# A change to a kernel

A Trainium2 kernel in raw Bass. Each change is traced through the code before it is run; then its result is given, and at the end why.

## The inputs

From the reference program:

~~~python
kernel_name = 'mk_perceiver_d1_seqx_r4_dd0b7d'
~~~

The reference program's inputs, by name, type and shape:

~~~text
x: float32 [16, 64, 256]
ctx_1024: float32 [16, 1601, 256]
L0_xattn_Wq: float32 [256, 512]
L0_xattn_Wk: float32 [256, 512]
L0_xattn_Wv: float32 [256, 512]
L0_xattn_Wo: float32 [512, 256]
L0_xattn_bo: float32 [256]
L0_attn_Wq: float32 [256, 256]
L0_attn_bq: float32 [256]
L0_attn_Wk: float32 [256, 256]
L0_attn_bk: float32 [256]
L0_attn_Wv: float32 [256, 256]
L0_attn_bv: float32 [256]
L0_attn_Wo: float32 [256, 256]
L0_attn_bo: float32 [256]
L0_ffn_w_gate: float32 [1024, 256]
L0_ffn_w_up: float32 [1024, 256]
L0_ffn_w_down: float32 [256, 1024]
~~~

## The kernel

This version passes the check below. Parts that the changes do not touch are left out, as marked.

~~~python
from contextlib import ExitStack
import concourse.bass as bass
from concourse import mybir
F32 = mybir.dt.float32
F32R = mybir.dt.float32r
BF16 = mybir.dt.bfloat16
ACT = mybir.ActivationFunctionType
ALU = mybir.AluOpType
AX = mybir.AxisListType
P = 128
BANK = 512
ROUND = 1.5 * 2.0 ** 23
MASKED = -1e30
def perceiver_layer(nc, a, out):
    NB, S, D = a["x"].shape
    M = a["ctx_nat"].shape[1]
    HID = a["xWq"].shape[1]
    DH = 64
    NH = HID // DH
    SCALE = DH ** -0.5
    KD = D // P
    NJ = NH // 2
    NQ = NH * S
    NT = -(-M // P)
    LAST = M - (NT - 1) * P
    NC = -(-M // BANK)
# ... lines 27 to 30 left out
    ROWS = NB * S
    RT = ROWS // P
    EPS = 1e-5
    NG = len(GR)
    NS = NJ * NC
# ... lines 36 to 38 left out
    FT = F // P
    QMAX, QEPS = 127.0, 1e-5
    assert (KD, len(CH), NG, NQ, RT) == (2, NC, 4, BANK, 8) and NC == 4 and NB % 2 == 0
    x_rows = a["x"].rearrange("b s d -> (b s) d").rearrange("(r p) d -> p r d", p=P)
    out_rows = out.rearrange("b s d -> (b s) d").rearrange("(r p) d -> p r d", p=P)
    with ExitStack() as ctx:
        def sb(name, shape, dt=F32):
            return ctx.enter_context(nc.sbuf_tensor(name, shape, dt))
        def sem(name):
            return ctx.enter_context(nc.semaphore(name))
        ps = [ctx.enter_context(nc.psum_tensor(f"bank{i}", [P, BANK], F32)) for i in range(8)]
        score_ps, turn_ps = ps[0:2], ps[2:4]
        acc_ps = (ps[4:6], ps[6:8])
        misc_ps = ps[6:8]
        ident = sb("ident", [P, P])
        ident16 = sb("ident16", [P, P], BF16)
        xs = sb("xs", [P, RT, D])
        heads = sb("heads", [P, NJ, ROWS])
# ... lines 57 to 70 left out
        qs_hi, qs_lo = (t[:, 1, :, :].rearrange("p k (m b r) -> p (k m) b r", m=2, b=2) for t in (acc_hi, acc_lo))
# ... lines 72 to 78 left out
        stats = sb("stats", [P, RT, 6])
        mv = sb("mv", [P, RT, 2])
        veps = sb("veps", [P, RT])
        rstd = sb("rstd", [P, RT])
        nhalf = sb("nhalf", [P, RT])
        prob1 = prob[:, 1, :, :].rearrange("p j m -> p (j m)")
        def xn(r):
            return prob1[:, r * D:(r + 1) * D]
        bo_bc = prob1[:, RT * D + KD * (ROWS + HID):RT * D + KD * (ROWS + HID) + D]
        xnT, wq = (prob1[:, at:at + KD * n].rearrange("p (k r) -> p k r", k=KD)
                   for at, n in ((RT * D, ROWS), (RT * D + KD * ROWS, HID)))
        PW = 2 * P
# ... lines 91 to 95 left out
        causal2 = sb("causal2", [P, 2, S])
        causal = sb("causal", [P, S], BF16)
# ... lines 98 to 100 left out
        w_mean = sb("w_mean", [P, 3])
        w_scale = sb("w_scale", [P, 3])
        hid_k = sb("hid_k", [P, 3])
        prob0 = prob[:, 0, :, :].rearrange("p j m -> p (j m)")
        w_raw = [prob0[:, n * KD * F:(n + 1) * KD * F] for n in range(3)]
        sq_raw = raw_t[:, :, :, :].rearrange("p a k n -> p a (k n)")
        ct_hi_f = ct_hi[:, :, :].rearrange("p k m -> p (k m)")
        ct_lo_f = ct_lo[:, :, :].rearrange("p k m -> p (k m)")
        def parts_at(m, n):
            return tuple(f[:, m:m + n * D].rearrange("p (k d) -> p k d", k=n) for f in (ct_hi_f, ct_lo_f))
        WO1, (AQ, AK, AV, AO) = parts_at(0, NJ), (parts_at(NJ * D + i * KD * D, KD) for i in range(4))
        both = prob[:, :, :, :].rearrange("p t j m -> p t (j m)")
        x_a = both[:, :, 0:D]
        q_sb = both[:, 0, D:D + KD * PW].rearrange("p (t o r) -> p t o r", t=2, o=KD)
        k_sb = both[:, 1, D:D + KD * PW].rearrange("p (t o r) -> p t o r", t=2, o=KD)
        at = D + KD * PW
# ... lines 117 to 123 stand in the diff
        at += D
        xn_f = both[:, :, at:at + D]
# ... lines 126 to 131 stand in the diff
        cn_hi_f = cn_hi[:, :, :].rearrange("p t d -> p (t d)")
        cn_lo_f = cn_lo[:, :, :].rearrange("p t d -> p (t d)")
        def pair_parts(at, n, w):
            return tuple(f[:, at:at + n * w].rearrange("p (k r) -> p k r", k=n) for f in (cn_hi_f, cn_lo_f))
        h_in = pair_parts(0, NJ, PW)
        xT = pair_parts(NJ * PW, KD, PW)
        oT = pair_parts((NJ + KD) * PW, KD, PW)
        raw_n_f = raw_n[:, :, :, :].rearrange("p a t d -> p (a t d)")
        VC = 4 * AD + 2
        v_blk = raw_n_f[:, 0:2 * FT * VC].rearrange("p (t g c) -> p t g c", t=2, g=FT)
        o_sb = raw_n_f[:, 2 * FT * VC:2 * FT * VC + 2 * D].rearrange("p (t d) -> p t d", t=2)
        at = 2 * FT * VC + 2 * D
        bo2_bc = raw_n_f[:, at:at + D]
        hq8 = sq_raw.bitcast(BF16)
# ... lines 146 to 152 left out
        rstd_p = sb("rstd_p", [P, 2, 2])
        spare = sb("spare", [P, 4])
        (amax, aclip, ainv, ascale, a2, c_h, hmax, hraw, habs, hinv, hs0, hscale, out_k) = (
            sb(name, [P, 2]) for name in ("amax", "aclip", "ainv", "ascale", "a2", "c_h", "hmax", "hraw", "habs", "hinv",
# ... lines 157 to 163 stand in the diff
        ld_n = [sem(f"ld_n{i}") for i in range(2)]
        stored = sem("stored")
        ident_ok = sem("ident_ok")
        pads_ok = sem("pads_ok")
        ln_v = sem("ln_v")
        ln_p = sem("ln_p")
        xn_ok = sem("xn_ok")
        xt_ok = sem("xt_ok")
        xt_out = sem("xt_out")
        q_ok = sem("q_ok")
        q_out = sem("q_out")
        qs_hi_ok = sem("qs_hi_ok")
        qs_ok = sem("qs_ok")
# ... lines 177 to 191 left out
        pt_lo_ok = sem("pt_lo_ok")
        pv_ok = sem("pv_ok")
# ... lines 194 to 207 left out
        ld_sq = [sem(f"ld_sq{n}") for n in range(3)]
# ... lines 209 to 212 left out
        sq_hi_ok = sem("sq_hi_ok")
        sq_lo_ok = sem("sq_lo_ok")
        zero_v = sem("zero_v")
        masks_ok = sem("masks_ok")
        causal_ok = sem("causal_ok")
# ... lines 218 to 224 left out
        hidk_ok = sem("hidk_ok")
        bo_ok = sem("bo_ok")
# ... lines 227 to 230 left out
        PAIRS = NB // 2
        def starts(b):
            return isinstance(b, int) and b == 0
# ... lines 234 to 243 left out
        def _(sp):
# ... lines 245 to 248 left out
            def load_n(b, g):
# ... lines 250 to 254 left out
                else:
                    sp.dma_start(raw_n[0:LAST, g % 2, 0, :], a["ctx_nat"][b, lo * P:M, :]).then_inc(ld_n[g % 2], 16)
            def batch(b, more_t, more_n):
                if more_t:
                    for c in (0, 1):
                        sp.wait_ge(t_lo_ok, b * NC + (NC + 3 + c))
                        load_t(b + 2, c)
                sp.wait_ge(n_lo_ok, b * NG + 2)
                load_n(b, 3)
                if more_n:
                    for g in (0, 1):
                        sp.wait_ge(n_lo_ok, b * NG + 3 + g)
                        load_n(b + 1, g)
                if more_t:
                    for c in (2, 3):
                        sp.wait_ge(t_lo_ok, b * NC + (2 * NC - 1 + c))
                        load_t(b + 2, c)
# ... lines 272 to 278 stand in the diff
            sp.dma_start(wkT, a["xWkT"].rearrange("(k p) n -> p k n", p=P)).then_inc(ld_w, 16)
            sp.dma_start(wv, a["xWv"].rearrange("(k p) n -> p k n", p=P)).then_inc(ld_w, 16)
            sp.dma_start(bo_bc, a["xbo"].partition_broadcast(P)).then_inc(ld_w, 16)
            for c in (2, 3):
                sp.wait_ge(t_lo_ok, c - 1)
# ... lines 284 to 286 left out
            for c in range(NC):
                sp.wait_ge(t_lo_ok, NC + c - 1)
                load_t(1, c)
            sp.wait_ge(n_lo_ok, 1)
            load_n(0, 2)
            with sp.Fori(0, NB // 2 - 1) as i:
# ... lines 293 to 320 left out
        def _(pool):
# ... lines 322 to 331 left out
            def split_t(b, c):
                lo, hi = CH[c]
                pool.wait_ge(t_hi_ok, b * NC + c + 1)
                pool.tensor_tensor(ct_lo[:, :, lo:hi], raw_t[:, c % 2, :, 0:hi - lo],
                                   ct_hi[:, :, lo:hi].bitcast(F32), ALU.subtract).then_inc(t_lo_ok, 1)
            def split_n(b, g):
# ... lines 338 to 340 left out
                pool.tensor_tensor(cn_lo[0:n, lo:hi, :], raw_n[0:n, g % 2, 0:hi - lo, :],
                                   cn_hi[0:n, lo:hi, :].bitcast(F32), ALU.subtract).then_inc(n_lo_ok, 1)
            def batch(b, pair, zero, more_t):
                split_n(b, 1)
                split_n(b, 2)
                if zero:
                    pool.wait_ge(ot_ok, pair * 2)
                    for tile in (acc_hi, acc_lo):
                        half = nhalf[:, 0:1].unsqueeze(2).broadcast_to([P, KD, NQ])
                        pool.tensor_tensor(tile[:, 1, :, :], half, half, ALU.subtract).then_inc(zero_q, 1)
                split_n(b, 3)
                if more_t:
                    split_t(b + 2, 0)
                split_n(b + 1, 0)
                if more_t:
# ... lines 356 to 363 stand in the diff
            for c in range(NC):
                split_t(1, c)
            pool.memset(causal2[:, :, :], 0.0).then_inc(masks_ok, 1)
            pool.memset(own[:, :], 1.0).then_inc(masks_ok, 1)
            pool.memset(ones[:, :], 1.0).then_inc(masks_ok, 1)
            pool.wait_ge(masks_ok, 3)
            pool.affine_select(out=causal2[:, :, :], in_=causal2[:, :, :], compare_op=ALU.is_ge, fill=MASKED,
                               base=0, pattern=[[-S, 2], [-1, S]], channel_multiplier=1).then_inc(masks_ok, 1)
            pool.affine_select(out=own[:, :], in_=own[:, :], compare_op=ALU.is_ge, fill=0.0,
                               base=0, pattern=[[-AD, HO]], channel_multiplier=1).then_inc(masks_ok, 1)
            pool.wait_ge(masks_ok, 5)
            pool.affine_select(out=own[:, :], in_=own[:, :], compare_op=ALU.is_ge, fill=0.0,
                               base=AD - 1, pattern=[[AD, HO]], channel_multiplier=-1).then_inc(masks_ok, 1)
            pool.wait_ge(xn_ok, RT)
            pool.wait_ge(ld_w, 48)
            pool.tensor_tensor(xs[:, :, :], xs[:, :, :], bo_bc.unsqueeze(1).broadcast_to([P, RT, D]),
                               ALU.add).then_inc(bo_ok, 1)
# ... lines 381 to 386 left out
            def split_square(n, slot_):
                pool.wait_ge(sq_hi_ok, n + 1)
                pool.tensor_tensor(ct_lo_f[:, n * 4 * D:(n + 1) * 4 * D], sq_raw[:, slot_, :],
                                   ct_hi_f[:, n * 4 * D:(n + 1) * 4 * D].bitcast(F32), ALU.subtract
                                   ).then_inc(sq_lo_ok, 1)
# ... lines 392 to 406 left out
                pool.tensor_tensor(rstd_p[:, n, :], var_p[:, n, :], nhalf[:, 0:2], ALU.pow).then_inc(T["rstd" + stage], 1)
# ... lines 408 to 423 left out
        def _(act):
            def split_t(b, c, scored):
                lo, hi = CH[c]
                if scored:
                    act.wait_ge(score_ok, b * NS + (NS // 2 + 2 * (c + 1) - NS))
                act.wait_ge(ld_t[c % 2], (b * 2 + (c // 2 + 1)) * 16)
                act.activation(ct_hi[:, :, lo:hi], raw_t[:, c % 2, :, 0:hi - lo], ACT.Copy).then_inc(t_hi_ok, 1)
            def split_n(b, g, read):
                lo, hi = GR[g]
                n = cols(hi - 1)
                if read:
                    act.wait_ge(pv_ok, b * NT + (hi - NT))
                act.wait_ge(ld_n[g % 2], (b * 2 + (g // 2 + 1)) * 16)
                act.activation(cn_hi[0:n, lo:hi, :], raw_n[0:n, g % 2, 0:hi - lo, :], ACT.Copy).then_inc(n_hi_ok, 1)
# ... lines 438 to 441 left out
            def split_qp(pair, g):
                m, k = g // KD, g % KD
                act.wait_ge(qp_ok, pair * NG_Q + (g + 1))
                act.activation(qp_hi[:, :, k, 2 * m * P:2 * (m + 1) * P].rearrange("p b (j r) -> p j b r", j=2),
                               pair_ps[g % 2], ACT.Copy).then_inc(qp_hi_ok, 1)
            def split_acc(b, par):
                act.wait_ge(pv_ok, b * NT + NT)
                for k in range(KD):
                    act.activation(acc_hi[:, par, k, :], acc_ps[par][k][:, :], ACT.Copy).then_inc(acc_hi_ok, 1)
# ... lines 451 to 465 stand in the diff
                        split_n(b, (t + 1) // 2, False)
                    if t == 5:
                        split_n(b, 3, False)
                    if more_n and t in (4, 5, 8, 9):
                        exps(b + 1, 1 - par, t % 4 + t // 8 * 2)
                    if more_t and t == 5:
                        split_t(b + 2, 0, True)
                    if more_n and t == 6:
                        split_n(b + 1, 0, True)
                    if more_t and t in (6, 7, 8):
# ... lines 476 to 496 stand in the diff
                split_qp(0, g)
# ... lines 498 to 526 stand in the diff
            def split_x(p):
                act.wait_ge(T["xt"], p + 1)
                act.activation(xT[0], a_ps[1][:, :].rearrange("p (k r) -> p k r", k=KD), ACT.Copy).then_inc(T["xt_hi"], 1)
            def take_qk(p):
                for name, o_sb_, bank, bias, scale in (("k", k_sb, 0, bias_qkv[:, 1, :], 1.0),
# ... lines 532 to 536 left out
                    if name == "k":
                        act.wait_ge(T["k_sb"], p * 2 + 2)
                        for h in range(ACT_HEADS):
                            act.activation(k_blk[:, :, :, h, :], keys, ACT.Copy, scale=own[:, h:h + 1]
# ... lines 541 to 566 left out
            def round_hidden(p):
                act.wait_ge(T["hscale"], p + 1)
                for t in range(2):
                    act.activation(hid[:, t, :], hid[:, t, :], ACT.Copy, bias=ROUND, scale=hscale[:, t:t + 1]
# ... lines 571 to 575 left out
                                   bias=bias_qkv[:, 2, k:k + 1], scale=1.0).then_inc(T["ot_hi"], 1)
            def take_hq(p):
                for t in range(2):
                    act.wait_ge(T["ht"], p * 2 + (t + 1))
                    act.activation(hqT[:, t, :], f_ps[2 * t][:, :].bitcast(BF16), ACT.Copy).then_inc(T["ht_out"], 1)
# ... lines 581 to 586 stand in the diff
                if pa is not None and not is_last(pa):
                    heads_in(pa + 1)
                if pf is not None:
                    take_gate(pf)
                    square_gate(pf)
                if pa is not None:
                    exp_turn(pa)
                if pf is not None:
                    round_hidden(pf)
                if pa is not None:
                    split_o(pa)
                if pf is not None:
                    take_hq(pf)
# ... lines 600 to 605 left out
        def _(dve):
            def take_scores(b, par, n):
                j, c = group(n)
                lo, hi = CH[c]
                dve.wait_ge(score_ok, b * NS + (n + 1))
                dve.tensor_scalar(prob[:, par, j, lo:hi], score_ps[n % 2][:, 0:hi - lo], SCALE, None,
                                  ALU.mult, ALU.max, accum_out=cmax[:, par, j, c:c + 1]).then_inc(score_out, 1)
            def row_max(b, par, pair):
                dve.wait_ge(score_out, b * NS + (pair + 1) * NS // 2)
                dve.tensor_reduce(nmax[:, par, 2 * pair:2 * pair + 2], cmax[:, par, 2 * pair:2 * pair + 2, :],
                                  AX.X, ALU.max, negate=True).then_inc(nmax_ok, 1)
            def normalise(b, par, j):
                dve.wait_ge(exp_ok, b * NJ + (j + 1))
                dve.reciprocal(rinv[:, par, j:j + 1], rsum[:, par, j:j + 1]).then_inc(rinv_ok, 1)
                dve.wait_ge(rinv_ok, b * NJ + (j + 1))
                dve.tensor_scalar(prob[:, par, j, :], prob[:, par, j, :], rinv[:, par, j:j + 1], None,
                                  ALU.mult).then_inc(prob_ok, 1)
            def split_p(b, par, t):
                s, n = slot(par, t), cols(t)
# ... lines 625 to 641 stand in the diff
                hi, lo = (q[:, :, k, 2 * m * P:2 * (m + 1) * P].rearrange("p b (j r) -> p j b r", j=2)
                          for q in (qp_hi, qp_lo))
                dve.wait_ge(qp_hi_ok, pair * NG_Q + (g + 1))
                dve.tensor_tensor(lo, pair_ps[g % 2], hi.bitcast(F32), ALU.subtract).then_inc(qp_lo_ok, 1)
            def split_acc(b, par):
                for k in range(KD):
                    dve.wait_ge(acc_hi_ok, b * KD + (k + 1))
                    dve.tensor_tensor(acc_lo[:, par, k, :], acc_ps[par][k][:, :], acc_hi[:, par, k, :].bitcast(F32),
                                      ALU.subtract).then_inc(acc_lo_ok, 1)
            def take_heads(pair):
                for m in range(2):
                    dve.wait_ge(ot_ok, pair * 2 + (m + 1))
                    for h in range(2):
                        rows = slice(h * DH, (h + 1) * DH)
                        dve.tensor_scalar(heads[rows, 2 * m:2 * m + 2, bass.ds(pair * 2 * S, 2 * S)]
                                          .rearrange("p j (b q) -> p j b q", b=2),
                                          pair_ps[m][rows, :, :, h * S:(h + 1) * S], 1.0, None,
                                          ALU.mult).then_inc(heads_ok, 1)
            def heads_in(p):
                src = heads[:, :, bass.ds(p * PW, PW)]
                dve.wait_ge(T["heads_hi"], p + 1)
# ... lines 663 to 678 stand in the diff
                        for n in (2 * t, 2 * t + 1):
                            if n < NS:
                                take_scores(b + 1, 1 - par, n)
                        if t in (3, 7):
                            row_max(b + 1, 1 - par, t // 4)
                        if t in (5, 6):
                            normalise(b + 1, 1 - par, t - 5)
# ... lines 686 to 695 stand in the diff
                        if t == 11:
                            dve.wait_ge(wsum_ok, 1)
                            dve.tensor_scalar(w_mean[:, :], score_ps[1][:, 0:3], 1.0 / (D * F), QEPS, ALU.mult, ALU.max
# ... lines 699 to 724 stand in the diff
            dve.tensor_copy(ident16[:, :], ident[:, :]).then_inc(ident_ok, 1)
            dve.wait_ge(w_lo_ok, 2)
            for n in range(NS):
# ... lines 728 to 741 stand in the diff
                batch(i * 2 + 2, 0, i + 1, True, True)
            batch(NB - 3, 1, PAIRS - 2, False, False)
            batch(NB - 2, 0, PAIRS - 1, False, True)
            batch(NB - 1, 1, PAIRS - 1, False, False, False)
            split_acc(NB - 1, 1)
            def weights_q(n):
                dve.wait_ge(wround_ok, n + 1)
# ... lines 749 to 768 stand in the diff
                    dve.bn_stats(stats_p[:, n, t, :], x[:, t, :]).then_inc(T["stats" + stage], 1)
                for t in range(2):
                    dve.wait_ge(T["stats" + stage], p * 2 + (t + 1))
                    dve.memset(spare[:, n * 2 + t:n * 2 + t + 1], 0.0)
                    dve.bn_aggr(mv_p[:, n, t, :], stats_p[:, n, t, :]).then_inc(T["mv" + stage], 1)
                dve.wait_ge(T["mv" + stage], p * 2 + 2)
                dve.tensor_scalar(var_p[:, n, :], mv_p[:, n, :, 1], EPS, None, ALU.add).then_inc(T["var" + stage], 1)
            def normalise_rows(n, stage, p, x, xn_):
                dve.wait_ge(T["rstd" + stage], p + 1)
                for t in range(2):
                    dve.tensor_scalar(xn_[:, t, :], x[:, t, :], mv_p[:, n, t, 0:1], rstd_p[:, n, t:t + 1],
                                      ALU.subtract, ALU.mult).then_inc(T["xn" + stage], 1)
# ... lines 781 to 814 left out
            def take_outputs(p):
                for t in range(2):
# ... lines 817 to 821 left out
                    for o in range(2):
                        dve.wait_ge(T["rinv"], p * 4 + (2 * t + o + 1))
                        for b in range(2):
                            rows = slice(b * S, (b + 1) * S)
# ... lines 826 to 865 left out
            def hidden(p):
                for t in range(2):
                    dve.wait_ge(T["relu2"], p * 2 + (t + 1))
                    dve.wait_ge(T["up"], p * 2 + (t + 1))
                    for o in range(2):
                        here = slice(o * BANK, (o + 1) * BANK)
# ... lines 872 to 904 left out
            def step(pa, pf):
# ... lines 906 to 922 left out
                if pf is not None:
                    hidden(pf)
                if pa is not None:
                    take_outputs(pa)
                if pf is not None:
                    quantise_hidden(pf)
                if pa is not None:
                    split_o(pa)
                    if pf is not None:
                        dve.wait_ge(T["kept"], pf + 1)
                    add_attention(pa)
                    statistics(1, "2", pa, x_f)
                    if not is_last(pa):
# ... lines 936 to 942 stand in the diff
            step(RT // 2 - 1, RT // 2 - 2)
            step(None, RT // 2 - 1)
        @block.tensor
# ... lines 946 to 953 stand in the diff
                    for i, (w, q) in enumerate(((wk_hi, qs_hi), (wk_hi, qs_lo), (wk_lo, qs_hi))):
                        last = pe.matmul(pair_ps[g % 2][:, j % 2, :, :], w[:, j, k * P:(k + 1) * P], q[:, j, :, :],
                                         start=(j == 2 * m and i == 0), stop=(i == 2), skip_group_check=True)
                last.then_inc(qp_ok, 1)
            def scores(b, par, pair, n, first):
# ... lines 959 to 961 left out
                if n == 0:
                    pe.wait_ge(qp_lo_ok, pair * NG_Q + NG_Q)
                if n < 2 * NC and n % 2 == 0:
                    pe.wait_ge(t_lo_ok, b * NC + (c + 1))
                if not (first and n < 2):
                    pe.wait_ge(score_out, b * NS + (n - 1))
                o = score_ps[n % 2][:, 0:w]
                parts = ((qp_hi, ct_hi), (qp_hi, ct_lo), (qp_lo, ct_hi))
                for i, (q, c_t) in enumerate(parts):
                    for k in range(KD):
                        last = pe.matmul(o, q[:, par, k, j * P:(j + 1) * P], c_t[:, k, lo:lo + w],
                                         start=(i == 0 and k == 0), stop=(i == 2 and k == KD - 1))
                last.then_inc(score_ok, 1)
            def turn(b, par, t):
                s, n = slot(par, t), cols(t)
                if t == 0:
                    pe.wait_ge(prob_ok, b * NJ + NJ)
                for j in range(NJ):
                    last = pe.transpose(turn_ps[s][0:n, j * P:(j + 1) * P], prob[:, par, j, t * P:t * P + n],
                                        ident[:, :])
                last.then_inc(turn_ok, 1)
            def pv(b, par, t):
# ... lines 984 to 988 left out
                for k in range(KD):
                    parts = ((cn_hi, pt_hi), (cn_hi, pt_lo), (cn_lo, pt_hi))
                    for i, (c_n, p_t) in enumerate(parts):
                        last = pe.matmul(acc_ps[par][k][:, :], c_n[0:n, t, k * P:(k + 1) * P], p_t[0:n, s, :],
                                         start=(t == 0 and i == 0), stop=(t == NT - 1 and i == 2),
                                         skip_group_check=True)
                last.then_inc(pv_ok, 1)
            def head_outputs(pair):
                pe.wait_ge(acc_lo_ok, pair * 2 * KD + 2 * KD)
                for j in range(NJ):
                    for i, (w, s) in enumerate(((wv_hi, acc_hi), (wv_hi, acc_lo), (wv_lo, acc_hi))):
                        for k in range(KD):
                            last = pe.matmul(pair_ps[j // 2][:, j % 2, :, :], w[:, k, j * P:(j + 1) * P],
                                             s[:, :, k, j * P:(j + 1) * P], start=(j % 2 == 0 and i == 0 and k == 0),
                                             stop=(i == 2 and k == KD - 1), skip_group_check=True)
                    if j % 2 == 1:
# ... lines 1005 to 1014 stand in the diff
                        pe.wait_ge(heads_ok, pair * 4)
# ... lines 1016 to 1021 stand in the diff
                    if after and t == 2:
                        head_outputs(pair - 1)
                    if fold and t >= NT - 1 - NG_Q and t < NT - 1:
                        if after and t == NT - 1 - NG_Q:
                            pe.wait_ge(heads_ok, pair * 4)
                        fold_q(pair + 1, t - (NT - 1 - NG_Q))
                    if not more_n and t == 10:
                        pe.wait_ge(wabs_ok, 3)
                        pe.wait_ge(masks_ok, 3)
# ... lines 1031 to 1044 stand in the diff
                    n = h * NJ + j
                    if n >= 2:
                        pe.wait_ge(q_out, n - 1)
                    for k in range(KD):
# ... lines 1049 to 1055 stand in the diff
                fold_q(0, g)
            pe.wait_ge(pads_ok, 3)
            for n in range(NS):
# ... lines 1059 to 1064 stand in the diff
                batch(i * 2 + 2, 0, i + 1, True, True)
            batch(NB - 3, 1, PAIRS - 2, False, False)
            batch(NB - 2, 0, PAIRS - 1, False, True)
            batch(NB - 1, 1, PAIRS - 1, False, False, False)
            def project(o, moving, weights, nk, cols_):
                mh, ml = moving
                wh, wl = weights
                for i, (m, w) in enumerate(((mh, wh), (mh, wl), (ml, wh))):
                    for k in range(nk):
                        last = pe.matmul(o, m[:, k, cols_], w[:, k, :], start=(i == 0 and k == 0),
                                         stop=(i == 2 and k == nk - 1), skip_group_check=True)
                return last
# ... lines 1077 to 1082 left out
            def turn_x(p):
                pe.wait_ge(T["xn1"], p * 2 + 2)
                for t in range(2):
                    for k in range(KD):
                        last = pe.transpose(a_ps[1][:, k * PW + t * P:k * PW + (t + 1) * P],
                                            xn_a[:, t, k * P:(k + 1) * P], ident[:, :])
                last.then_inc(T["xt"], 1)
            def qkv(p):
                pe.wait_ge(T["xt_lo"], p + 1)
                for name, bank, (wh, wl) in (("k_ps", 0, AK), ("q_ps", 2, AQ)):
                    first = True
                    for o in range(KD):
                        for n, (w, x_t) in enumerate(((wh, xT[0]), (wh, xT[1]), (wl, xT[0]))):
                            for k in range(KD):
                                last = pe.matmul(a_ps[bank][:, o * PW:(o + 1) * PW], w[:, k, o * P:(o + 1) * P],
# ... lines 1098 to 1103 left out
            def turn_xq(p):
                for t in range(2):
                    pe.wait_ge(T["xq"], p * 2 + (t + 1))
                    for k in range(KD):
                        last = pe.transpose(f_ps[2 * t + 1][:, :].bitcast(BF16)[:, k * P:(k + 1) * P],
                                            xq[:, t, k * P:(k + 1) * P], ident16[:, :])
                    last.then_inc(T["xqt"], 1)
            def inner(p, m, name):
                for t in range(2):
# ... lines 1113 to 1116 left out
                    for o in range(2):
                        for k in range(KD):
                            last = pe.matmul(f_ps[2 * t + o][:, :], xqT[:, t, k * P:(k + 1) * P],
                                             w_q8[m][:, 2 * k + o, :], start=(k == 0), stop=(k == KD - 1))
                    last.then_inc(T[name], 1)
            def scores_a(p):
                for t in range(2):
# ... lines 1124 to 1128 left out
                    for o in range(KD):
# ... lines 1130 to 1132 left out
                        for b in range(2):
                            last = pe.matmul(a_ps[2 * t + o][b * S:(b + 1) * S, :], q_sb[:, t, o, b * S:(b + 1) * S],
                                             k_blk[:, t, 2 * o + b, :, :], start=False, stop=True, skip_group_check=True)
                    last.then_inc(T["score"], 1)
            def turn_soft(p):
                for t in range(2):
                    pe.wait_ge(T["exp"], p * 2 + (t + 1))
                    for g in range(FT):
                        last = pe.transpose(a_ps[2 * t + g // 4][:, g % 4 * P:(g % 4 + 1) * P],
                                            soft[:, t, 2 * g:2 * g + 2, :], ident[:, :])
                    last.then_inc(T["turned"], 1)
            def values(p):
                for t in range(2):
                    pe.wait_ge(T["turned_out"], p * 4 + (2 * t + 2))
                    for g in range(FT):
                        last = pe.matmul(a_ps[2 * t + g // 4][:, g % 4 * VC:(g % 4 + 1) * VC], pT[:, t, g, :],
                                         v_blk[:, t, g, :], start=(g % 4 == 0), stop=True, skip_group_check=True)
                    last.then_inc(T["pv"], 1)
            def turn_o(p):
                pe.wait_ge(T["o"], p * 8 + 8)
                for t in range(2):
                    for k in range(KD):
                        last = pe.transpose(a_ps[0][:, k * PW + t * P:k * PW + (t + 1) * P],
# ... lines 1156 to 1161 left out
            def turn_hq(p):
                for t in range(2):
                    pe.wait_ge(T["hq"], p * 2 + (t + 1))
                    for g in range(FT):
                        last = pe.transpose(f_ps[2 * t][:, :].bitcast(BF16)[:, g * P:(g + 1) * P],
                                            hq[:, t, g * P:(g + 1) * P], ident16[:, :])
                    last.then_inc(T["ht"], 1)
            def ffn_out(p):
                for t in range(2):
                    pe.wait_ge(T["ht_out"], p * 2 + (t + 1))
                    for g in range(FT):
                        last = pe.matmul(f_ps[2 * t + 1][:, 0:D], hqT[:, t, g * P:(g + 1) * P],
                                         w_q8[2][:, g // 2, g % 2 * D:(g % 2 + 1) * D], start=(g == 0), stop=(g == FT - 1))
                    last.then_inc(T["y3"], 1)
            def step(pa, pf):
# ... lines 1177 to 1183 left out
                if pf is not None:
                    inner(pf, 1, "up")
                if pa is not None:
# ... lines 1187 to 1189 left out
                if pf is not None:
                    turn_hq(pf)
                if pa is not None:
                    attention_out(pa)
                    if not is_last(pa):
                        cross_out(pa + 1)
                if pf is not None:
# ... lines 1197 to 1206 stand in the diff
            with pe.Fori(0, RT // 2 - 2) as i:
                step(i + 1, i)
            step(RT // 2 - 1, RT // 2 - 2)
            step(None, RT // 2 - 1)
# ... lines 1211 to 1247 left out
~~~

## The check

Each version is built for the chip and then run in the instruction-level simulator with its race detector on. The run must end, and the outputs must be finite and agree with the reference within bounds. A version can fail by a data race, a semaphore race, a deadlock, NaN or inf, wrong values, a read of memory that it has not written, or a refusal by the build. The simulator fills memory that was never written with NaN and refuses most reads of bytes that still belong to an earlier tile.

## Change 1, to the kernel above

~~~diff
--- before.py
+++ after.py
@@ -117,7 +117,6 @@
         k_blk = both[:, :, at:at + 4 * BANK].rearrange("p t (n h k) -> p t n h k", n=4, h=HO)
         pT = both[:, :, at:at + AH * S].rearrange("p t (g r) -> p t g r", g=FT)
         at += 4 * BANK
-        xn_a = both[:, :, at:at + D]
         soft = both[:, :, at:at + AH * S].rearrange("p t (h k) -> p t h k", h=AH)
         at += AH * S
         x_f = both[:, :, at:at + D]
@@ -126,6 +125,7 @@
         relu = both[:, :, at:at + F]
         hid = both[:, :, at + F:at + 2 * F]
         at += 2 * F
+        xn_a = both[:, :, at:at + D]
         xq8 = both[:, :, at:at + D].bitcast(BF16)
         xq, xqT = xq8[:, :, 0:D], xq8[:, :, D:2 * D]
         assert at + D <= NJ * M
@@ -157,7 +157,7 @@
                                           "hs0", "hscale", "out_k"))
         wkT = prob[:, 0, 1, 0:NJ * D].rearrange("p (k n) -> p k n", k=NJ)
         wv = prob[:, 0, 2, 0:KD * HID].rearrange("p (k n) -> p k n", k=KD)
-        ld_x = sem("ld_x")
+        ld_x = [sem(f"ld_x{h}") for h in range(2)]
         ld_wq = sem("ld_wq")
         ld_w = sem("ld_w")
         ld_t = [sem(f"ld_t{i}") for i in range(2)]
@@ -272,7 +272,9 @@
                 if more_n:
                     sp.wait_ge(n_lo_ok, b * NG + NG + 1)
                     load_n(b + 1, 2)
-            sp.dma_start(xs[:, :, :], x_rows).then_inc(ld_x, 16)
+            for h in range(2):
+                sp.dma_start(xs[:, h * RT // 2:(h + 1) * RT // 2, :], x_rows[:, h * RT // 2:(h + 1) * RT // 2, :]
+                             ).then_inc(ld_x[h], 16)
             sp.dma_start(wq, a["xWq"].rearrange("(k p) n -> p k n", p=P)).then_inc(ld_wq, 16)
             load_t(0, 0)
             load_t(0, 1)
@@ -356,8 +358,10 @@
                     for c in range(1, NC):
                         split_t(b + 2, c)
             pool.wait_ge(pads_ok, 1)
-            pool.wait_ge(ln_v, 3 * RT)
-            pool.tensor_tensor(rstd[:, :], veps[:, :], nhalf[:, :], ALU.pow).then_inc(ln_p, 1)
+            for h in range(2):
+                here = slice(h * RT // 2, (h + 1) * RT // 2)
+                pool.wait_ge(ln_v, (h + 1) * (RT + 1))
+                pool.tensor_tensor(rstd[:, here], veps[:, here], nhalf[:, here], ALU.pow).then_inc(ln_p, 1)
             for c in range(NC):
                 split_t(0, c)
             split_n(0, 0)
@@ -451,15 +455,20 @@
             def split_p(b, par, t):
                 s, n = slot(par, t), cols(t)
                 act.wait_ge(turn_ok, b * NT + (t + 1))
+                if not starts(b) or t >= 2:
+                    act.wait_ge(pv_ok, b * NT + (t - 1))
                 act.activation(pt_hi[0:n, s, :], turn_ps[s][0:n, :], ACT.Copy).then_inc(pt_hi_ok, 1)
             def heads_in(p):
                 act.activation(h_in[0], heads[:, :, bass.ds(p * PW, PW)], ACT.Copy).then_inc(T["heads_hi"], 1)
+            def split_square(n, slot_):
+                act.wait_ge(ld_sq[n], 16 if n == 0 else 32)
+                act.activation(ct_hi_f[:, n * 4 * D:(n + 1) * 4 * D], sq_raw[:, slot_, :], ACT.Copy).then_inc(sq_hi_ok, 1)
             def batch(b, par, pair, fold, more_t, more_n=True):
                 for t in range(NT):
-                    if t < NT - 1:
-                        split_p(b, par, t + 1)
+                    if t + 2 < NT:
+                        split_p(b, par, t + 2)
                     elif more_n:
-                        split_p(b + 1, 1 - par, 0)
+                        split_p(b + 1, 1 - par, t + 2 - NT)
                     if t == 0 and not starts(b):
                         split_acc(b - 1, 1 - par)
                     if t in (1, 3):
@@ -476,21 +485,25 @@
                         split_t(b + 2, t - 5, True)
                     if fold and t >= NT - NG_Q:
                         split_qp(pair + 1, t - (NT - NG_Q))
-                    if not more_n and t == 8:
+                    if not more_n and t == 6:
                         heads_in(0)
-            for r in range(RT):
-                act.wait_ge(xt_ok, r + 1)
-                act.activation(xnT[:, :, r * P:(r + 1) * P],
-                               turn_ps[r % 2][:, 0:D].rearrange("p (k q) -> p k q", k=KD), ACT.Copy
-                               ).then_inc(xt_out, 1)
-                if r == 0:
-                    split_t(0, 0, False)
-                    split_t(0, 1, False)
-            def take_q(h):
-                for j in range(NJ):
+                    if not more_n and t == 11:
+                        split_square(2, 0)
+            def take_rows(h):
+                for r in range(h * RT // 2, (h + 1) * RT // 2):
+                    act.wait_ge(xt_ok, r + 1)
+                    act.activation(xnT[:, :, r * P:(r + 1) * P],
+                                   turn_ps[r % 2][:, 0:D].rearrange("p (k q) -> p k q", k=KD), ACT.Copy
+                                   ).then_inc(xt_out, 1)
+            take_rows(0)
+            split_t(0, 0, False)
+            split_t(0, 1, False)
+            def take_q(h, js):
+                for j in js:
                     act.wait_ge(q_ok, h * NJ + j + 1)
                     act.activation(heads[:, j, h * BANK:(h + 1) * BANK], misc_ps[j % 2][:, :], ACT.Copy).then_inc(q_out, 1)
-            take_q(0)
+            take_q(0, range(NJ))
+            take_rows(1)
             split_t(0, 2, False)
             split_t(0, 3, False)
             for g in range(NG_Q):
@@ -498,29 +511,31 @@
             split_n(0, 0, False)
             exps(0, 0, 0)
             exps(0, 0, 1)
-            for c in range(NC):
-                split_t(1, c, True)
+            split_t(1, 0, True)
+            split_t(1, 1, True)
             exps(0, 0, 2)
+            take_q(1, (0, 1))
             exps(0, 0, 3)
-            take_q(1)
+            take_q(1, (2, 3))
             split_p(0, 0, 0)
+            split_p(0, 0, 1)
+            split_t(1, 2, True)
+            split_t(1, 3, True)
             batch(0, 0, 0, True, True)
             with act.Fori(0, PAIRS - 2) as i:
                 batch(i * 2 + 1, 1, i, False, True)
                 batch(i * 2 + 2, 0, i + 1, True, True)
             batch(NB - 3, 1, PAIRS - 2, False, True)
             batch(NB - 2, 0, PAIRS - 1, False, False)
-            def split_square(n, slot_):
-                act.wait_ge(ld_sq[n], 16 if n == 0 else 32)
-                act.activation(ct_hi_f[:, n * 4 * D:(n + 1) * 4 * D], sq_raw[:, slot_, :], ACT.Copy).then_inc(sq_hi_ok, 1)
             split_square(0, 0)
             split_square(1, 1)
             batch(NB - 1, 1, PAIRS - 1, False, False, False)
             split_acc(NB - 1, 1)
-            for n in range(3):
+            def round_weights(n):
                 act.wait_ge(wscale_ok, 1)
                 act.activation(w_raw[n], w_raw[n], ACT.Copy, bias=ROUND, scale=w_scale[:, n:n + 1]).then_inc(wround_ok, 1)
-            split_square(2, 0)
+            round_weights(0)
+            round_weights(1)
             act.wait_ge(ld_b, 48)
             act.activation(bias_q[:, :], bias_qkv[:, 0, :], ACT.Copy, scale=AD ** -0.5).then_inc(biasq_ok, 1)
             act.wait_ge(biasq_ok, 1)
@@ -581,6 +596,8 @@
             def step(pa, pf):
                 if pa is not None:
                     split_x(pa)
+                    if pf is None:
+                        round_weights(2)
                     take_qk(pa)
                 if pf is not None:
                     take_xq(pf)
@@ -625,17 +642,19 @@
                 dve.wait_ge(pt_hi_ok, b * NT + (t + 1))
                 dve.tensor_tensor(pt_lo[0:n, s, :], turn_ps[s][0:n, :], pt_hi[0:n, s, :].bitcast(F32),
                                   ALU.subtract).then_inc(pt_lo_ok, 1)
-            def place_q(pair):
+            def place_q(pair, m):
+                tiles_ = slice(2 * m, 2 * m + 2)
                 dve.wait_ge(zero_q, 2 if starts(pair) else pair * 2)
                 parts = []
                 for h in range(2):
                     rows = slice(h * DH, (h + 1) * DH)
-                    q = heads[rows, :, bass.ds(pair * 2 * S, 2 * S)].rearrange("p j (b q) -> p j b q", b=2)
-                    parts.append((h + 1, q, qs_hi[rows, :, :, h * S:(h + 1) * S], qs_lo[rows, :, :, h * S:(h + 1) * S]))
+                    q = heads[rows, tiles_, bass.ds(pair * 2 * S, 2 * S)].rearrange("p j (b q) -> p j b q", b=2)
+                    here = slice(h * S, (h + 1) * S)
+                    parts.append((2 * m + h + 1, q, qs_hi[rows, tiles_, :, here], qs_lo[rows, tiles_, :, here]))
                 for n, q, hi, lo in parts:
                     dve.tensor_scalar(hi, q, 1.0, None, ALU.mult).then_inc(qs_hi_ok, 1)
                 for n, q, hi, lo in parts:
-                    dve.wait_ge(qs_hi_ok, pair * 2 + n)
+                    dve.wait_ge(qs_hi_ok, pair * 4 + n)
                     dve.tensor_tensor(lo, q, hi.bitcast(F32), ALU.subtract).then_inc(qs_ok, 1)
             def split_qp(pair, g):
                 m, k = g // KD, g % KD
@@ -663,16 +682,17 @@
                 dve.tensor_tensor(h_in[1], src, h_in[0].bitcast(F32), ALU.subtract).then_inc(T["heads_lo"], 1)
             def batch(b, par, pair, fold, after, more_n=True):
                 for t in range(NT):
-                    if t < NT - 1:
-                        split_p(b, par, t + 1)
+                    if t + 2 < NT:
+                        split_p(b, par, t + 2)
                     elif more_n:
-                        split_p(b + 1, 1 - par, 0)
+                        split_p(b + 1, 1 - par, t + 2 - NT)
                     if t == 0 and not starts(b):
                         split_acc(b - 1, 1 - par)
                     if after and t == 3:
                         take_heads(pair - 1)
                     if fold and t == 6:
-                        place_q(pair + 1)
+                        place_q(pair + 1, 0)
+                        place_q(pair + 1, 1)
                     if fold and t >= NT - NG_Q:
                         split_qp(pair + 1, t - (NT - NG_Q))
                     if more_n:
@@ -686,10 +706,10 @@
                         if t in (9, 10):
                             normalise(b + 1, 1 - par, t - 7)
                     else:
-                        if t == 8:
+                        if t == 6:
                             heads_in(0)
-                        if t in (4, 6, 8):
-                            n = t // 2 - 2
+                        if t in (2, 4, 8):
+                            n = t // 3
                             dve.wait_ge(ld_f[n], 16)
                             dve.tensor_reduce(w_abs[:, n:n + 1], w_raw[n], AX.X, ALU.add, apply_absolute_value=True
                                               ).then_inc(wabs_ok, 1)
@@ -699,26 +719,31 @@
                                               ).then_inc(wmean_ok, 1)
                             dve.wait_ge(wmean_ok, 1)
                             dve.reciprocal(w_scale[:, :], w_mean[:, :]).then_inc(wscale_ok, 1)
-            dve.wait_ge(ld_x, 16)
-            for r in range(RT):
-                dve.bn_stats(stats[:, r, :], xs[:, r, :]).then_inc(ln_v, 1)
-            for r in range(RT):
-                dve.wait_ge(ln_v, r + 1)
-                dve.bn_aggr(mv[:, r, :], stats[:, r, :]).then_inc(ln_v, 1)
-            dve.wait_ge(ln_v, 2 * RT)
-            for r in range(RT):
-                dve.tensor_scalar(veps[:, r:r + 1], mv[:, r, 1:2], EPS, None, ALU.add).then_inc(ln_v, 1)
-            dve.wait_ge(ln_p, 1)
-            for r in range(RT):
-                dve.tensor_scalar(xn(r), xs[:, r, :], mv[:, r, 0:1], rstd[:, r:r + 1],
-                                  ALU.subtract, ALU.mult).then_inc(xn_ok, 1)
+            HR = RT // 2
+            for h in range(2):
+                rs = range(h * HR, (h + 1) * HR)
+                dve.wait_ge(ld_x[h], 16)
+                for r in rs:
+                    dve.bn_stats(stats[:, r, :], xs[:, r, :]).then_inc(ln_v, 1)
+                for r in rs:
+                    dve.wait_ge(ln_v, h * (2 * HR + 1) + (r - h * HR + 1))
+                    dve.bn_aggr(mv[:, r, :], stats[:, r, :]).then_inc(ln_v, 1)
+                dve.wait_ge(ln_v, h * (2 * HR + 1) + 2 * HR)
+                dve.tensor_scalar(veps[:, h * HR:(h + 1) * HR], mv[:, h * HR:(h + 1) * HR, 1], EPS, None, ALU.add
+                                  ).then_inc(ln_v, 1)
+            for h in range(2):
+                dve.wait_ge(ln_p, h + 1)
+                for r in range(h * HR, (h + 1) * HR):
+                    dve.tensor_scalar(xn(r), xs[:, r, :], mv[:, r, 0:1], rstd[:, r:r + 1],
+                                      ALU.subtract, ALU.mult).then_inc(xn_ok, 1)
             dve.wait_ge(ld_w, 48)
             for i, (w, hi, lo) in enumerate(((wkT, wk_hi, wk_lo), (wv, wv_hi, wv_lo))):
                 dve.tensor_copy(hi[:, :, :], w).then_inc(w_hi_ok, 1)
                 dve.wait_ge(w_hi_ok, i + 1)
                 dve.tensor_tensor(lo[:, :, :], w, hi[:, :, :].bitcast(F32), ALU.subtract).then_inc(w_lo_ok, 1)
-            dve.wait_ge(q_out, NJ)
-            place_q(0)
+            for m in range(2):
+                dve.wait_ge(q_out, 2 * m + 2)
+                place_q(0, m)
             for g in range(NG_Q):
                 split_qp(0, g)
             dve.wait_ge(ident_ok, 2)
@@ -728,14 +753,14 @@
                 take_scores(0, 0, n)
                 if n in (NS // 2 - 1, NS - 1):
                     row_max(0, 0, n // (NS // 2))
-                if n == NS - 3:
-                    normalise(0, 0, 0)
-                    normalise(0, 0, 1)
+            normalise(0, 0, 0)
+            normalise(0, 0, 1)
             normalise(0, 0, 2)
             normalise(0, 0, 3)
             dve.wait_ge(q_out, 2 * NJ)
             dve.wait_ge(bo_ok, 1)
             split_p(0, 0, 0)
+            split_p(0, 0, 1)
             batch(0, 0, 0, True, False)
             with dve.Fori(0, PAIRS - 2) as i:
                 batch(i * 2 + 1, 1, i, False, False)
@@ -749,20 +774,6 @@
                 dve.tensor_scalar(w_q8[n], w_raw[n].rearrange("p (n c) -> p n c", n=NJ), ROUND - 1.0, ROUND, ALU.max, ALU.subtract).then_inc(wclip_ok, 1)
                 dve.wait_ge(wclip_ok, n + 1)
                 dve.tensor_scalar(w_q8[n], w_q8[n], 1.0, None, ALU.min).then_inc(wq8_ok, 1)
-            weights_q(0)
-            weights_q(1)
-            take_heads(PAIRS - 1)
-            dve.scalar_tensor_tensor(out=hid_k[:, 0:1], in0=w_mean[:, 0:1], scalar=QMAX ** -3, in1=w_mean[:, 0:1],
-                                     op0=ALU.mult, op1=ALU.mult).then_inc(hidk_ok, 1)
-            dve.wait_ge(hidk_ok, 1)
-            dve.tensor_tensor(hid_k[:, 1:2], hid_k[:, 0:1], w_mean[:, 1:2], ALU.mult).then_inc(hidk_ok, 1)
-            dve.tensor_scalar(hid_k[:, 2:3], w_mean[:, 2:3], 1.0 / QMAX, None, ALU.mult).then_inc(hidk_ok, 1)
-            dve.wait_ge(hidk_ok, 3)
-            dve.wait_ge(masks_ok, 6)
-            for h in range(2):
-                dve.tensor_copy(causal[h * S:(h + 1) * S, :], causal2[h * S:(h + 1) * S, h, :]).then_inc(causal_ok, 1)
-            dve.wait_ge(zero_v, 3)
-            dve.wait_ge(bo_ok, 1)
             def statistics(n, stage, p, x):
                 for t in range(2):
                     dve.wait_ge(T["x" + stage], p * 2 + (t + 1))
@@ -936,7 +947,21 @@
                         norm_cross(pa + 1)
                 if pf is not None:
                     add_ffn(pf)
+            weights_q(0)
             norm_cross(0)
+            weights_q(1)
+            take_heads(PAIRS - 1)
+            dve.scalar_tensor_tensor(out=hid_k[:, 0:1], in0=w_mean[:, 0:1], scalar=QMAX ** -3, in1=w_mean[:, 0:1],
+                                     op0=ALU.mult, op1=ALU.mult).then_inc(hidk_ok, 1)
+            dve.wait_ge(hidk_ok, 1)
+            dve.tensor_tensor(hid_k[:, 1:2], hid_k[:, 0:1], w_mean[:, 1:2], ALU.mult).then_inc(hidk_ok, 1)
+            dve.tensor_scalar(hid_k[:, 2:3], w_mean[:, 2:3], 1.0 / QMAX, None, ALU.mult).then_inc(hidk_ok, 1)
+            dve.wait_ge(hidk_ok, 3)
+            dve.wait_ge(masks_ok, 6)
+            for h in range(2):
+                dve.tensor_copy(causal[h * S:(h + 1) * S, :], causal2[h * S:(h + 1) * S, h, :]).then_inc(causal_ok, 1)
+            dve.wait_ge(zero_v, 3)
+            dve.wait_ge(bo_ok, 1)
             step(0, None)
             with dve.Fori(0, RT // 2 - 2) as i:
                 step(i + 1, i)
@@ -946,8 +971,8 @@
         def _(pe):
             def fold_q(pair, g):
                 m, k = g // KD, g % KD
-                if g == 0:
-                    pe.wait_ge(qs_ok, pair * 2 + 2)
+                if k == 0:
+                    pe.wait_ge(qs_ok, pair * 4 + (2 * m + 2))
                 if g >= 2:
                     pe.wait_ge(qp_lo_ok, pair * NG_Q + (g - 1))
                 for j in (2 * m, 2 * m + 1):
@@ -1005,10 +1030,9 @@
                         last.then_inc(ot_ok, 1)
             def batch(b, par, pair, fold, after, more_n=True):
                 for t in range(NT):
-                    if t < NT - 1:
-                        turn(b, par, t + 1)
-                    elif more_n:
-                        turn(b + 1, 1 - par, 0)
+                    if t + 2 < NT:
+                        pe.wait_ge(pt_lo_ok, b * NT + (t + 1))
+                        turn(b, par, t + 2)
                     if t == 0 and par == 1 and more_n:
                         pe.wait_ge(qp_lo_ok, pair * NG_Q + 2 * NG_Q)
                     if t == 0 and not more_n:
@@ -1016,6 +1040,8 @@
                     if t == 0 and after:
                         pe.wait_ge(acc_lo_ok, pair * 2 * KD - KD)
                     pv(b, par, t)
+                    if more_n and t + 2 >= NT:
+                        turn(b + 1, 1 - par, t + 2 - NT)
                     if more_n and 2 * t < NS:
                         for n in (2 * t, 2 * t + 1):
                             scores(b + 1, 1 - par, pair + par, n, False)
@@ -1031,14 +1057,15 @@
                         pe.matmul(score_ps[1][:, 0:3], ones[:, :], w_abs[:, :], start=True, stop=True
                                   ).then_inc(wsum_ok, 1)
             pe.wait_ge(ident_ok, 2)
-            for r in range(RT):
-                pe.wait_ge(xn_ok, r + 1)
-                if r >= 2:
-                    pe.wait_ge(xt_out, r - 1)
-                for k in range(KD):
-                    last = pe.transpose(turn_ps[r % 2][:, k * P:(k + 1) * P], xn(r)[:, k * P:(k + 1) * P], ident[:, :])
-                last.then_inc(xt_ok, 1)
-            pe.wait_ge(ld_wq, 16)
+            def turn_rows(h):
+                for r in range(h * RT // 2, (h + 1) * RT // 2):
+                    pe.wait_ge(xn_ok, r + 1)
+                    if r >= 2:
+                        pe.wait_ge(xt_out, r - 1)
+                    for k in range(KD):
+                        last = pe.transpose(turn_ps[r % 2][:, k * P:(k + 1) * P], xn(r)[:, k * P:(k + 1) * P],
+                                            ident[:, :])
+                    last.then_inc(xt_ok, 1)
             def project_q(h):
                 pe.wait_ge(xt_out, (h + 1) * RT // 2)
                 for j in range(NJ):
@@ -1049,7 +1076,10 @@
                         last = pe.matmul(misc_ps[n % 2][:, :], wq[:, k, j * P:(j + 1) * P],
                                          xnT[:, k, h * BANK:(h + 1) * BANK], start=(k == 0), stop=(k == KD - 1))
                     last.then_inc(q_ok, 1)
+            turn_rows(0)
+            pe.wait_ge(ld_wq, 16)
             project_q(0)
+            turn_rows(1)
             pe.wait_ge(w_lo_ok, 1)
             pe.wait_ge(q_out, NJ)
             for g in range(NG_Q):
@@ -1059,6 +1089,7 @@
                 scores(0, 0, 0, n, True)
             project_q(1)
             turn(0, 0, 0)
+            turn(0, 0, 1)
             batch(0, 0, 0, True, False)
             with pe.Fori(0, PAIRS - 2) as i:
                 batch(i * 2 + 1, 1, i, False, False)
@@ -1197,10 +1228,11 @@
                     ffn_out(pf)
                 if pa is not None and not is_last(pa):
                     turn_x(pa + 1)
-            pe.wait_ge(sq_lo_ok, 3)
+            pe.wait_ge(sq_lo_ok, 1)
             cross_out(0)
             head_outputs(PAIRS - 1)
             turn_x(0)
+            pe.wait_ge(sq_lo_ok, 3)
             pe.wait_ge(causal_ok, 2)
             step(0, None)
             pe.wait_ge(wq8_ok, 3)
~~~

### Trace

1. Hunks in order.
 - `xn_a` moves from the start of `soft` to the start of `xq8`.
 - `ld_x` becomes two semaphores, and the `xs` load is cut in halves.
 - Pool computes `rstd` in two halves on `ln_v` and `ln_p`.
 - ACT `split_p` gains a `pv_ok` wait, and `split_square` is defined earlier.
 - ACT, DVE and PE `batch` look two tiles ahead instead of one, in `turn_ps` and `pt_hi`/`pt_lo`.
 - The start-up (`take_rows`, `take_q`, `split_t(1, c)`) is reordered.
 - `round_weights` is split, with n=2 inside `step(0, None)`.
 - `place_q` goes by m, with 4 increments a pair on `qs_hi_ok` and `qs_ok`.
 - `heads_in(0)` moves to t=6 and `w_abs` to t=2, 4, 8.
 - DVE LN is halved, and `norm_cross(0)` moves ahead of `weights_q(1)`.
 - PE gets `turn_rows(h)`, and its `sq_lo_ok` wait is split.

2. Sizes. NQ = BANK and NJ = 4 give S = 64 and HID = 512; RT = 8 gives NB = 16. The two banks written by `inner` give F = 1024, KD·F = 2048, and AH·S = 1024. Offsets in `both`: x_a 0–256, q_sb/k_sb 256–768, k_blk 768–2816, soft 2816–3840, x_f 3840–4096, relu from 4096, hid 5120–6144, xq8 and the new `xn_a` 6144–6400. `w_raw[0..2]` fills 0–6144 of prob0. The kept assert needs 6400 <= 4·M, so M >= 1600 and NT is 13 to 16. `xn_a` now lies outside every `w_raw`.

3. Does early `norm_cross(0)` damage weights? x_a (0–256) lies in `w_raw[0]`, but `weights_q(0)` precedes it on DVE and waits `wclip_ok` after its read. The writes at 2048 and above belong to k_blk, later. ACT `take_qk(0)` follows `qkv`, which waits `T["xt_lo"]`. DVE raises that in `step(0, None)`, after `weights_q(1)`. `w_raw[2]` is rounded by ACT after `split_x(0)`. The place of DVE `weights_q(2)` is left out; PE needs `wq8_ok` 3 only after `step(0, None)`.

4. Does steady-state `xn_a` collide with xq/xqT? `norm_cross(pa + 1)` comes after `hidden(pf)`, which waits `T["up"]`, so both `inner` reads of xqT are over. The other direction is that xq of the next step must follow `turn_x(pa + 1)`. DVE lines 906 to 922 are left out; DVE's low split of x needs `xt_hi`, which ACT raises after `T["xt"]`. Whether it precedes the xq write is not printed. This stays as a residual.

5. Layer norm. DVE per half: 4 bn_stats, 4 bn_aggr, 1 add = 9. Waits in half 0: 1..4, then 8; in half 1: 10..13, then 17. Pool waits `(h + 1) * (RT + 1)` = 9 and 18. These match. `h * RT // 2` gives 0 and 4, then 8. The operand `mv[:, h * HR:(h + 1) * HR, 1]` is [P, 4], like its output. `ln_p` reaches 1 and 2, one per half. Each `ld_x[h]` has one DMA and a wait for the full 16, which the Trainium skill's DMA page gives as the sign of landed data.

6. Start-up order. PE: rows 0–3, `project_q(0)`, rows 4–7, `fold_q`. ACT: rows 0–3, two splits, `take_q(0)`, rows 4–7. Row r=4 waits `xt_out` 3, and `project_q(0)` waits 4; neither needs a later ACT action. `project_q(1)` waits `xt_out` 8. Its n=4 waits `q_out` 3, and n=6 waits 5, which `take_q(1, (0, 1))` supplies. ACT reaches that after exps 2, which needs only DVE's row_max after all the scores.

7. DVE waits `bo_ok` before `split_p(0, 0, 0)`, and Pool reaches `bo_ok` only after `split_t(1, 3)`, which ACT now does after two `split_p` calls. Is that a cycle? `split_p(0, 0, 0)` and `(0, 0, 1)` on ACT wait only `turn_ok` 1 and 2, since `starts(b)` and t < 2. PE issues both turns with no `pt_lo_ok` wait, into different slots. ACT then feeds Pool, and Pool feeds DVE. No cycle.

8. `place_q`. Per pair, n = 1, 2 for m=0 and 3, 4 for m=1, against `qs_hi_ok` pair·4+n. PE at g=0 waits `qs_ok` pair·4+2 and at g=2 pair·4+4. `q_out` 2 covers heads j=0, 1, and 4 covers j=2, 3. Every partition start is 0 or 64. Counts agree.

9. Slot reuse. `turn(t + 2)` overwrites the `turn_ps` slot of tile t after `pt_lo_ok` b·NT+t+1; DVE waited for ACT's `pt_hi_ok`, so both readers are done. `split_p(t')` overwrites `pt_hi` after `pv_ok` b·NT+t'-1, which means pv(t'-2) is done. For t'=0 of b+1 the target is (b+1)·NT-1, pv(NT-2). DVE's `pt_lo` write inherits this through `pt_hi_ok`. Tail turns come after `pv(b, t)`, whose own wait is left out; it must consume `pt_lo` of that tile. Two live tiles are in two different banks, so no bank collision of the kind the Trainium skill's PSUM page describes.

10. Deadlock from the added depth. ACT trip t now needs pv(t). Groups 1, 2, 3 are split at t=1, 3, 5, so they must begin at tile 2, 4, 6 or later. GR is left out; four groups over 13–16 tiles suggest about four tiles each, beginning near 4, 8 and 12. The tail turn at t=NT-2 (11 or later) needs `prob_ok` from DVE t=10, whose `split_p(12)` belongs to this batch when NT = 13. Thus no cycle. `fold_q` g=2 at t=NT-3 needs `qp_lo` of DVE t=NT-4, whose `split_p(NT-2)` PE has already turned. For NT=13 the first ACT/DVE `split_qp` is t=9, right after `fold_q` 0 at t=8.

11. Batch tail and par 1. PE t=0 waits `qp_lo_ok` for the whole pair after `turn(b, par, 2)`, whose wait is `pt_lo` of tile 0. DVE supplies that at NT-2 and the last `split_qp` at NT-1, after `split_p(b+1, 1)`, already turned by PE at NT-1. `split_acc(b-1)` on DVE at t=0 follows pv(b, 0), and `head_outputs` at PE t=2 waits later than that. Open.

12. `heads_in(0)` at t=6 overwrites cn tiles 0–3 (NJ·PW = 1024 = 4·D). On ACT the preceding `split_p(8)` waited `pv_ok` b·NT+7, tiles 0–6 read. DVE follows through `heads_hi`. Ordered.

13. `w_abs`: t//3 for 2, 4, 8 is 0, 1, 2, and `wabs_ok` 3 comes at t=8 before PE's t=10. SP's issue order for `ld_f` is left out. If `load_n(NB-1, 3)` comes first, it needs `split_n` 1 at ACT t=1, reachable with DVE held at t=2 after `split_p(4)`.

14. `split_square(2, 0)` at t=11 writes ct 2048–3072, whose scores readers ended in batch NB-2. Its load needs the slot 0 low split on Pool, and also ACT's `split_n` 3 at t=5, earlier. PE `cross_out(0)` uses WO1, 0–1024, covered by `sq_lo_ok` 1. AQ to AO are used after the wait for 3. `bo_ok` for early `norm_cross(0)` was already awaited before the first `split_p`. Pool's order before the first `rstd1` is left out.

15. Weighing. No printed line shows a fault. The riskiest new access is the `pt_hi` write two tiles ahead, closed by `act.wait_ge(pv_ok, b * NT + (t - 1))`. Residual doubt sits in the unseen SP, Pool and DVE step order. The forecast is a pass.

Verdict before the run: it passes the check (chance of passing: 83 in 100).

### Result

The version passed the check.

## Why change 1 passed

A near version failed with a semaphore race:

~~~text
SemaphoreRace: DVE (I-1346) waits for semaphore $100 ld_x >= 16, which can be met by SP (I-52) (incremented it to 16) and also by SP (I-53) (incremented it to 32): on hardware the wait may pass after either.
~~~

From that version to this one:

~~~diff
--- before.py
+++ after.py
@@ -118,5 +118,4 @@
         pT = both[:, :, at:at + AH * S].rearrange("p t (g r) -> p t g r", g=FT)
         at += 4 * BANK
-        xn_a = both[:, :, at:at + D]
         soft = both[:, :, at:at + AH * S].rearrange("p t (h k) -> p t h k", h=AH)
         at += AH * S
@@ -127,4 +126,5 @@
         hid = both[:, :, at + F:at + 2 * F]
         at += 2 * F
+        xn_a = both[:, :, at:at + D]
         xq8 = both[:, :, at:at + D].bitcast(BF16)
         xq, xqT = xq8[:, :, 0:D], xq8[:, :, D:2 * D]
@@ -158,5 +158,5 @@
         wkT = prob[:, 0, 1, 0:NJ * D].rearrange("p (k n) -> p k n", k=NJ)
         wv = prob[:, 0, 2, 0:KD * HID].rearrange("p (k n) -> p k n", k=KD)
-        ld_x = sem("ld_x")
+        ld_x = [sem(f"ld_x{h}") for h in range(2)]
         ld_wq = sem("ld_wq")
         ld_w = sem("ld_w")
@@ -275,5 +275,5 @@
             for h in range(2):
                 sp.dma_start(xs[:, h * RT // 2:(h + 1) * RT // 2, :], x_rows[:, h * RT // 2:(h + 1) * RT // 2, :]
-                             ).then_inc(ld_x, 16)
+                             ).then_inc(ld_x[h], 16)
             sp.dma_start(wq, a["xWq"].rearrange("(k p) n -> p k n", p=P)).then_inc(ld_wq, 16)
             load_t(0, 0)
@@ -723,5 +723,5 @@
             for h in range(2):
                 rs = range(h * HR, (h + 1) * HR)
-                dve.wait_ge(ld_x, 16 * h + 16)
+                dve.wait_ge(ld_x[h], 16)
                 for r in rs:
                     dve.bn_stats(stats[:, r, :], xs[:, r, :]).then_inc(ln_v, 1)
~~~

The place that could break most easily is the split load of `xs`. SP issues both halves with no wait between them, so both can be in flight. DVE then reads half 0 on its own wait.

This version gives each half its own semaphore: `ld_x = [sem(f"ld_x{h}") for h in range(2)]`, `.then_inc(ld_x[h], 16)` and `dve.wait_ge(ld_x[h], 16)`. Only one DMA can bring each semaphore to 16.

The near version put both halves on one `ld_x` and waited for `16 * h + 16`. Its message says the wait for 16 can be met by I-52 or by I-53. The deciding rule is in the message and in the Trainium skill's DMA page. A DMA's 16 increments come from engines that finish independently, so increments of a second DMA in flight can fill the count before the first has fully landed. `bn_stats` could then read stale rows of `xs`.

The diff also moves `xn_a`. Its old place, 2816 to 3072 in prob0, lies inside `w_raw[1]` (2048 to 4096). `norm_cross(0)` now precedes `weights_q(1)`, so the old place would likely spoil weights. The near version still had it there, but no run with only that fault is shown. The new place, 6144 to 6400, is above all three `w_raw`. The message does not report this overlap.

On a chip. No chip run of this version is shown, and a pass in the simulator leaves that open.

The trace in hindsight. The forecast was right. Step 5 decided it with "Each `ld_x[h]` has one DMA and a wait for the full 16"; step 2 closed the other risk by placing `xn_a` outside every `w_raw`. Step 3 is false in "The writes at 2048 and above belong to k_blk": by the code `k_blk` covers 768 to 2816, and `soft`, `x_f`, `relu` and `hid` follow above it. Steps 4, 9, 10, 13 and 14 rested partly on left-out lines: the DVE step order, `slot`, the wait in `pv`, `GR`, and the SP and Pool order. The pass settles those doubts for the simulator only. Step 11 ends "Open", though its printed waits close: DVE's `split_acc` needs pv(b, 0), and `head_outputs` comes at t=2.

To carry over. When one DMA is cut into several that are in flight together and a consumer waits for them one at a time, check that each has its own semaphore. When a write is moved ahead of other work, check that its bytes lie outside every buffer that work still reads.
